# A change to a kernel

A Trainium2 kernel in raw Bass. Each change is traced through the code before it is run; then its result is given, and at the end why.

## The inputs

From the reference program:

~~~python
kernel_name = 'mk_adj_preln_d1_adj_r2_9de3f3'
_drawn_inputs = setup_inputs
def setup_inputs(seed: int=0):
    np.random.seed(seed)
    _w = jnp.asarray
    def _rec_inputs():
        import jax
        import jax.numpy as jnp
        _gk = jax.random.key(seed)
        x = -0.003407 + 1.001 * jax.random.normal(jax.random.fold_in(_gk, 1), (3327, 128), jnp.float32)
        _w = (1.0 + jnp.arange(3327, dtype=jnp.float32)) ** (-0.5)
        _w = _w / _w.mean()
        _pij = jnp.clip(0.00120228 * _w[:, None] * _w[None, :], 0.0, 1.0)
        _a = jax.random.uniform(jax.random.fold_in(_gk, 2), (3327, 3327)) < _pij
        _a = jnp.logical_or(_a, jnp.swapaxes(_a, -1, -2))
        _a = jnp.logical_or(_a, jnp.eye(3327, dtype=bool))
        _af = _a.astype(jnp.float32)
        _af = _af * jax.random.uniform(jax.random.fold_in(_gk, 3), (3327, 3327), jnp.float32, 0.05, 1)
        adj = _af
        return (x, adj)
    x, adj = _rec_inputs()
    def _L0_gnn_setup():
        import jax, jax.numpy as jnp
        import numpy as np
        N = 512
        IN_DIM = 128
        OUT_DIM = 128
        HEADS = 4
        def _gatv2_head(x, A_shape, w1, w2, a, Wlin):
            x1 = x @ w1
            x2 = x @ w2
            E = jax.nn.leaky_relu(x1[:, None, :] + x2[None, :, :], negative_slope=0.01)
            s = E @ a
            s = jnp.tanh(s / 8.0) * 8.0
            s = jnp.exp(s) * A_shape
            s = s / jnp.sum(s, axis=-1, keepdims=True)
            out = s @ x @ Wlin.T
            return jax.nn.leaky_relu(out, negative_slope=0.01)
        key = jax.random.key(seed)
        ks = jax.random.split(key, 7)
        x = jax.random.normal(ks[0], (N, IN_DIM), dtype=jnp.float32)
        A_shape = jax.random.uniform(ks[1], (N, N), dtype=jnp.float32)
        w1 = jax.random.normal(ks[2], (HEADS, IN_DIM, OUT_DIM), dtype=jnp.float32)
        w2 = jax.random.normal(ks[3], (HEADS, IN_DIM, OUT_DIM), dtype=jnp.float32)
        a = jax.random.normal(ks[4], (HEADS, OUT_DIM), dtype=jnp.float32)
        Wlin = jax.random.normal(ks[5], (HEADS, OUT_DIM, IN_DIM), dtype=jnp.float32) * (1.0 / np.sqrt(IN_DIM))
        w = jax.random.normal(ks[6], (OUT_DIM * HEADS, OUT_DIM), dtype=jnp.float32)
        return {'x': x, 'A_shape': A_shape, 'w1': w1, 'w2': w2, 'a': a, 'Wlin': Wlin, 'w': w}
    _L0_gnn_all = _L0_gnn_setup()
    _L0_gnn_in = {k: v for k, v in _L0_gnn_all.items() if k in ('w1', 'w2', 'a', 'Wlin', 'w')}
    del _L0_gnn_all
    return {'x': x, 'adj': adj, 'L0_gnn_w1': _L0_gnn_in['w1'], 'L0_gnn_w2': _L0_gnn_in['w2'], 'L0_gnn_a': _L0_gnn_in['a'], 'L0_gnn_Wlin': _L0_gnn_in['Wlin'], 'L0_gnn_w': _L0_gnn_in['w']}
def setup_inputs(seed=0):
    import zlib
    import numpy as np
    out = dict(_drawn_inputs(seed))
    spreads = {}
    factors = {}
    for name, (base, spread) in spreads.items():
        noise = np.random.default_rng([zlib.crc32(name.encode()), seed]).standard_normal(out[name].shape)
        drawn = base * np.exp(spread * noise) if base else spread * noise
        out[name] = jnp.asarray(drawn.astype(out[name].dtype))
    for name, factor in factors.items():
        out[name] = (out[name] * factor).astype(out[name].dtype)
    return out
~~~

## The kernel

This version passes the check below. Parts that the changes do not touch are left out, as marked.

~~~python
import concourse.bass as bass
from concourse import mybir
from contextlib import ExitStack
P = 128
def gatv2_kernel(nc, x, adj, w1, w2, a, wlin, w, out):
    f32, bf16 = mybir.dt.float32, mybir.dt.bfloat16
    u32, i32 = mybir.dt.uint32, mybir.dt.int32
    ALU, ACT, AX = mybir.AluOpType, mybir.ActivationFunctionType, mybir.AxisListType
    N, D = x.shape
    H = w1.shape[0]
    HD = H * D
    NB = (N + P - 1) // P
    LAST = N - P
    SEG = 8
    SW = (N + SEG - 1) // SEG
    NP = SEG * SW
    TOP = 8
    CAND = SEG * TOP
    RANKS = CAND // TOP
    PAIR = 2 * TOP
    REC = 20
    R_COL, R_KEYF, R_KEYU, R_BLK = 8, 16, 17, 18
    FIRST = 1
    CAP = FIRST + NB * P * RANKS * (SW // TOP)
    FILLERS = 5
    FAR = float(1 << 22)
    XW = HD + H
    TW = HD + H + D
    SLOPE = 0.01
    EPS = 1e-5
    ROUND = float(1 << 23)
    LO = 4
    assert NB % 2 == 0 and NB <= 32 and SW % TOP == 0 and CAP + FILLERS * P < FAR
    x1_dram = nc.dram_tensor("x1_table", (NB * P, XW), f32).ap()
    x2h_dram = nc.dram_tensor("x2h_table", (N, TW), f32).ap()
    list_dram = nc.dram_tensor("unit_list", (CAP + FILLERS * P, REC), f32).ap()
    ctx = ExitStack()
    with ctx:
        def sb(name, shape, dt):
            return ctx.enter_context(nc.sbuf_tensor(name, shape, dt))
        def pb(name, shape):
            return ctx.enter_context(nc.psum_tensor(name, shape, f32))
        def sem(name):
            return ctx.enter_context(nc.semaphore(name))
        ident = sb("ident", [P, P], f32)
        before = sb("before", [P, P], bf16)
        ones = sb("ones", [P, P], bf16)
        zeros = sb("zeros", [P, HD], bf16)
# ... lines 49 to 66 left out
        wlinT = sb("wlinT", [P, H, P], f32)
        w_sb = sb("w_sb", [P, H, P], f32)
        x_all = sb("x_all", [P, NB, D], f32)
# ... lines 70 to 74 left out
        adj_t = [sb(f"adj_t{v}", [P, NP], f32) for v in range(2)]
# ... lines 76 to 78 left out
        C_NEG, C_ROW, C_SEG = SEG, SEG + 1, SEG + 2
# ... lines 80 to 84 left out
        B_LO, M_LO, B_HI, M_HI, PER = range(5)
# ... lines 86 to 88 left out
        c_val = sb("c_val", [P, SEG, TOP], f32)
        c_idx = sb("c_idx", [P, SEG, TOP], u32)
        c_col = sb("c_col", [P, CAND], f32)
        key = sb("key", [P, CAND], f32)
# ... lines 93 to 98 left out
        top = sb("top", [P, 2, TOP], f32)
        match = sb("match", [P, PAIR, CAND], f32)
        far_top = sb("far_top", [P, 2, TOP], f32)
        rec_out = sb("rec_out", [P, 2, REC], f32)
# ... lines 103 to 112 left out
        rec = [sb(f"rec{u}", [P, REC], f32) for u in range(2)]
        adj_w = [sb(f"adj_w{u}", [P, TOP], f32) for u in range(2)]
        row_key = [sb(f"row_key{u}", [P, REC - R_KEYF], f32) for u in range(2)]
        ends = [sb(f"ends{u}", [1, 4], i32) for u in range(2)]
        x1_g = [sb(f"x1_g{u}", [P, XW], f32) for u in range(2)]
        g = [sb(f"g{u}", [P, TOP, TW], f32) for u in range(2)]
        h_g = [sb(f"h_g{u}", [P, TOP, D], f32) for u in range(2)]
# ... lines 120 to 127 left out
        onehot = [sb(f"onehot{z}", [P, P], f32) for z in range(2)]
        acc = sb("acc", [P, NB, HD + H], f32)
        x_norm = diag[:, 0:NB, :]
        x_sq = acc[:, :, 0:D]
        sign_dump = g[0][:].rearrange("p s c -> p (s c)")[:, 0:NP]
        den_inv = sb("den_inv", [P, 2, H], f32)
        y_t = sb("y_t", [P, 2, D], f32)
        mean_h = g[0][:].rearrange("p s c -> p (s c)")[:, 0:2 * HD].rearrange("p (v c) -> p v c", v=2)
        mean_hT = g[0][:].rearrange("p s c -> p (s c)")[:, 2 * HD:4 * HD]
        relu_T = g[1][:].rearrange("p s c -> p (s c)")[:, 0:2 * HD]
        leaky_T = g[1][:].rearrange("p s c -> p (s c)")[:, 2 * HD:4 * HD]
        banks = [pb(f"bank{i}", [P, 1024]) for i in range(4)]
        ps_t = banks[0][:, 0:512]
        ps_x1 = banks[0][:, 512:1024]
        ps_x2 = banks[1][:, 0:512]
        ps_xa = banks[1][:, 512:1024]
        ps_pos = banks[2][:, 0:512]
        ps_unit = banks[2][:, 512:1024]
        ps_row = [banks[3], banks[0]]
        s_x = sem("x_in")
        s_w = sem("weights_in")
        s_const = sem("constants_set")
        s_token = {e: sem(f"token_{e}") for e in ("sp", "act", "pe", "dve", "pool")}
# ... lines 151 to 174 left out
        s_rec_out = sem("records_out")
# ... lines 176 to 179 left out
        s_rec = [sem(f"records_in{u}") for u in range(2)]
        s_adj_w = [sem(f"adj_weights_in{u}") for u in range(2)]
        s_keys = [sem(f"row_keys_in{u}") for u in range(2)]
# ... lines 183 to 185 left out
        s_max_hi = sem("max_of_last_slots")
# ... lines 187 to 191 left out
        s_diag = sem("diagonals_ready")
# ... lines 193 to 198 left out
        s_mean = sem("means_ready")
        s_meanT_ps = sem("meansT_in_psum")
        s_meanT = sem("meansT_copied")
        s_lin_ps = sem("wlin_product_in_psum")
        s_relu = sem("relu_out_ready")
        s_lin = sem("leaky_out_ready")
        s_y_ps = sem("w_product_in_psum")
        s_y = sem("y_ready")
        s_out = sem("y_out")
        s_y_free = sem("y_left")
        RANGE_STEPS = 9
        SETUP_CONST = 14
        SETUP_W = 5 * 16
        def wait_turn(eng, who, s, value):
            eng.wait_ge(s, value)
            eng.sem_inc(s_token[who])
        def first_row(b):
            is_last = (b + (32 - (NB - 1))) >> 5
            row = b * P - is_last * (NB * P - N)
            return row.with_bounds(min_val=0, max_val=LAST)
        def next_block(k):
            return (k + 1).with_bounds(min_val=1, max_val=NB - 1)
        def tile_pairs(eng):
            n_units = eng.value_load(n_list[0:1, 0:1], min_val=0, max_val=CAP)
            n_tiles = (n_units + (P - 1)) >> 7
            return eng.snap((n_tiles + 3) >> 1)
        block = ctx.enter_context(nc.Block())
        @block.sync
        def _(sp):
            sp.dma_start(x_all[:, 0:NB - 1, :], x[0:(NB - 1) * P, :].rearrange("(b p) d -> p b d", p=P)).then_inc(s_x, 16)
            sp.dma_start(x_all[:, NB - 1, :], x[LAST:N, :]).then_inc(s_x, 16)
            sp.dma_start(w1_sb[:].rearrange("p (h o) -> p h o", h=H), w1.rearrange("h i o -> i h o")).then_inc(s_w, 16)
            sp.dma_start(w2_sb[:].rearrange("p (h o) -> p h o", h=H), w2.rearrange("h i o -> i h o")).then_inc(s_w, 16)
            sp.dma_start(a_sb[:], a.rearrange("(z h) o -> z (h o)", z=1).to_broadcast((P, HD))).then_inc(s_w, 16)
            sp.dma_start(wlin_sb[:], wlin.rearrange("h o i -> o h i")).then_inc(s_w, 16)
            sp.dma_start(w_sb[:], w.rearrange("(h o) n -> o h n", h=H)).then_inc(s_w, 16)
            with sp.Fori(0, NB // 2) as i:
                for v in range(2):
                    wait_turn(sp, "sp", s_adj_free, i * 2 + v + 1)
                    sp.dma_start(adj_t[v][:, 0:N], adj[bass.ds(first_row(i * 2 + v), P), :]).then_inc(s_adj[v], 16)
            sp.wait_ge(s_list, 1)
            n_pairs = tile_pairs(sp)
            for u in range(2):
                if u == 1:
                    sp.sem_inc(s_adj_w[u], 16)
                sp.sem_inc(s_keys[u], 32)
            sp.dma_start(rec[0][:], list_dram[FIRST:FIRST + P, :]).then_inc(s_rec[0], 16)
            with sp.Fori(0, n_pairs) as i:
                for u in range(2):
                    t = i * 2 + u
                    wait_turn(sp, "sp", s_max_hi, t + 1)
                    sp.dma_start(rec[1 - u][:], list_dram[bass.ds((t + 1) * P + FIRST, P), :]).then_inc(s_rec[1 - u], 16)
                    wait_turn(sp, "sp", s_prob, t + 1)
                    sp.dma_start(adj_w[u][:], list_dram[bass.ds(t * P + FIRST, P), 0:TOP]).then_inc(s_adj_w[u], 16)
                    wait_turn(sp, "sp", s_tile, t + 1)
                    sp.dma_start(row_key[u][:], list_dram[bass.ds(t * P + FIRST, P), R_KEYF:REC]).then_inc(s_keys[u], 16)
                    sp.dma_start(ends[u][:].bitcast(f32).rearrange("o (e z) -> o e z", z=2),
                                 list_dram[bass.ds(t * P + FIRST - 1, 2, P), R_BLK:REC]
                                 .rearrange("(o e) z -> o e z", o=1)).then_inc(s_keys[u], 16)
            for u in range(2):
                wait_turn(sp, "sp", s_rec[u], n_pairs * 16 + 16 * (1 - u))
                wait_turn(sp, "sp", s_adj_w[u], n_pairs * 16 + 16 * u)
                wait_turn(sp, "sp", s_keys[u], n_pairs * 32 + 32)
            with sp.Fori(0, NB // 2) as i:
                wait_turn(sp, "sp", s_y, i + 1)
                for v in range(2):
                    sp.dma_start(out[bass.ds(first_row(i * 2 + v), P), :], y_t[:, v, :]).then_inc(s_out, 16)
                    wait_turn(sp, "sp", s_out, (i * 2 + v + 1) * 16)
                sp.sem_inc(s_y_free, 1)
            sp.wait_ge(s_out, NB * 16)
        @block.gpsimd
        def _(pool):
            def const(ins):
                ins.then_inc(s_const, 1)
            def iota(t, pattern, base=0, mult=0):
                return pool.iota(t, pattern, base=base, channel_multiplier=mult, allow_small_or_imprecise_dtypes=True)
            const(pool.memset(ident[:], 0.0))
# ... lines 276 to 322 left out
                pool.memset(ends[u][:], 0)
                pool.memset(unit_den[u][:], 0.0)
            for z in range(2):
                pool.dma_start(list_dram[0:1, z * (REC // 2):(z + 1) * (REC // 2)],
                               zeros[0:1, 0:REC].bitcast(f32)).then_inc(s_rec_out, 16)
            with pool.Fori(0, NB // 2) as i:
                for v in range(2):
                    b = i * 2 + v
                    wait_turn(pool, "pool", s_row_cnt, b + 1)
                    pool.partition_all_reduce(most[v][:], count_max[v][:], P,
                                              bass.bass_isa.ReduceOp.max).then_inc(s_range, 1)
                    wait_turn(pool, "pool", s_range, b * RANGE_STEPS + 1)
                    pool.tensor_tensor(n_steps[0][:], most[v][0:1, :], per_step[:], ALU.mult).then_inc(s_range, 1)
# ... lines 336 to 380 left out
            def gather(u, slots, s):
                for k in slots:
                    pool.indirect_dma_start(g[u][:, k, :], None, x2h_dram, bass.IndirectOffsetOnAxis(
                        ap=rec[u][:, R_COL + k:R_COL + k + 1].bitcast(u32), axis=0), bounds_check=N - 1,
                        oob_is_err=False).then_inc(s, 16)
            def gather_lo(u):
                pool.indirect_dma_start(x1_g[u][:], None, x1_dram, bass.IndirectOffsetOnAxis(
                    ap=rec[u][:, R_KEYU:R_KEYU + 1].bitcast(u32), axis=0), bounds_check=NB * P - 1,
                    oob_is_err=False).then_inc(s_g_lo[u], 16)
                gather(u, range(LO), s_g_lo[u])
# ... lines 391 to 405 left out
        def _(act):
# ... lines 407 to 415 left out
            with act.Fori(0, NB // 2) as i:
                for v in range(2):
# ... lines 418 to 441 left out
                    wait_turn(act, "act", s_tab_out[1 - v], i * 32 + 32)
                    act.dma_start(x1_dram[bass.ds(b * P, P), :], x1_t[v][:]).then_inc(s_tab_out[v], 16)
                    act.dma_start(x2h_dram[bass.ds(first_row(b), P), :], x2h_t[v][:]).then_inc(s_tab_out[v], 16)
            act.wait_ge(s_list, 1)
            n_pairs = tile_pairs(act)
            with act.Fori(0, n_pairs) as i:
                for u in range(2):
                    t = i * 2 + u
                    wait_turn(act, "act", s_unit_ps, t + 1)
                    nc.scalar.activation(unit_sum[:], ps_unit, ACT.Copy).then_inc(s_unit, 1)
                    wait_turn(act, "act", s_g_lo[u], (i + 1) * (16 * (LO + 1)))
                    wait_turn(act, "act", s_g_hi[u], (i + 1) * (16 * (TOP - LO)))
                    nc.scalar.activation(h_g[u][:], g[u][:, :, XW:TW], ACT.Copy).then_inc(s_h_g, 1)
                    wait_turn(act, "act", s_prob, t + 2)
                    for k in range(TOP):
                        for h in range(H):
                            last = nc.scalar.activation(diag[:, k * H + h, :], ident[:], ACT.Copy,
                                                        scale=prob[:, k, h:h + 1])
                        last.then_inc(s_diag, 1)
                    wait_turn(act, "act", s_score, t + 2)
                    nc.scalar.activation(e_tanh[:], score[:].rearrange("p s h -> p (s h)"), ACT.Tanh, scale=0.125)
                    act.drain()
                    nc.scalar.activation(e_exp[:], e_tanh[:], ACT.Exp, scale=8.0).then_inc(s_exp, 1)
            def copy_means(i):
                for v in range(2):
                    wait_turn(act, "act", s_meanT_ps, i * 2 + v + 1)
                    nc.scalar.activation(
                        mean_hT.rearrange("p (h v r) -> p h v r", h=H, v=2)[:, :, v, :],
                        (ps_t if v == 0 else ps_x1).rearrange("p (h r) -> p h r", h=H), ACT.Copy).then_inc(s_meanT, 1)
            def relu(i):
                wait_turn(act, "act", s_lin_ps, i + 1)
                nc.scalar.activation(relu_T, banks[1][:], ACT.Relu, scale=1.0 - SLOPE).then_inc(s_relu, 1)
            copy_means(0)
            with act.Fori(0, NB // 2 - 1) as i:
                relu(i)
                copy_means(i + 1)
            relu(NB // 2 - 1)
        @block.tensor
        def _(pe):
            pe.wait_ge(s_const, SETUP_CONST)
            pe.wait_ge(s_w, SETUP_W)
            for h in range(H):
                last = nc.tensor.transpose(ps_x1[:, h * P:(h + 1) * P], wlin_sb[:, h, :], ident[:])
            last.then_inc(s_wlinT_ps, 1)
            nc.tensor.matmul(ps_unit, zeros[:, 0:P], zeros[:], start=True, stop=True).then_inc(s_unit_ps, 1)
            pe.wait_ge(s_wlinT, 1)
# ... lines 488 to 508 left out
            def to_rows(n, z=0):
                if z == 0:
                    wait_turn(pe, "pe", s_row_used, n + 1)
                wait_turn(pe, "pe", s_hot, n + 1)
                nc.tensor.matmul(ps_row[z][:, 0:HD], onehot[z][:], unit_sum[:], start=True, stop=True)
                nc.tensor.matmul(ps_row[z][:, HD:HD + H], onehot[z][:], unit_den[u][:], start=True,
                                 stop=True).then_inc(s_row, 1)
            with pe.Fori(0, n_pairs) as i:
                for u in range(2):
                    t = i * 2 + u
                    wait_turn(pe, "pe", s_keys[u], i * 32 + 32)
                    lo = pe.value_load(ends[u][0:1, 0:1], min_val=0, max_val=NB - 1)
                    hi = pe.value_load(ends[u][0:1, 2:3], min_val=0, max_val=NB - 1)
                    wait_turn(pe, "pe", s_unit, t + 1)
                    to_rows(t + lo)
                    with pe.If(hi > lo):
# ... lines 525 to 528 left out
                    for k in range(TOP):
                        wait_turn(pe, "pe", s_diag, t * TOP + (TOP + k + 1))
                        for h in range(H):
                            last = nc.tensor.matmul(ps_unit[:, h * P:(h + 1) * P], diag[:, k * H + h, :],
                                                    h_g[1 - u][:, k, :], start=(k == 0 and h == 0),
                                                    stop=(k == TOP - 1), skip_group_check=True)
                    last.then_inc(s_unit_ps, 1)
            def means_transposed(i):
                wait_turn(pe, "pe", s_mean, i + 1)
                for v in range(2):
                    for h in range(H):
                        last = nc.tensor.transpose((ps_t if v == 0 else ps_x1)[:, h * P:(h + 1) * P],
                                                   mean_h[:, v, h * P:(h + 1) * P], ident[:])
                    last.then_inc(s_meanT_ps, 1)
            def times_wlin(i):
                wait_turn(pe, "pe", s_meanT, i * 2 + 2)
                for h in range(H):
                    last = nc.tensor.matmul(banks[1][:, 2 * h * P:2 * (h + 1) * P], wlinT[:, h, :],
                                            mean_hT[:, 2 * h * P:2 * (h + 1) * P], start=True, stop=True)
                last.then_inc(s_lin_ps, 1)
            def times_w(i):
                wait_turn(pe, "pe", s_lin, i + 1)
                for v in range(2):
                    for h in range(H):
                        last = nc.tensor.matmul(ps_pos[:, v * P:(v + 1) * P],
                                                leaky_T[:, (2 * h + v) * P:(2 * h + v + 1) * P], w_sb[:, h, :],
                                                start=(h == 0), stop=(h == H - 1))
                last.then_inc(s_y_ps, 1)
            means_transposed(0)
            with pe.Fori(0, NB // 2 - 1) as i:
                times_wlin(i)
                means_transposed(i + 1)
                times_w(i)
            times_wlin(NB // 2 - 1)
            times_w(NB // 2 - 1)
        @block.vector
        def _(dve):
            V = nc.vector
            V.memset(x1_g[0][:], 0.0).then_inc(s_row_used, 1)
            V.memset(x1_g[1][:], 0.0).then_inc(s_max_hi, 1)
            V.memset(base[:], float(FIRST)).then_inc(s_prob, 1)
            V.memset(onehot[0][:], 0.0).then_inc(s_y_free, 1)
            V.memset(prob[:], 0.0).then_inc(s_score, 1)
            V.memset(score[:], 0.0).then_inc(s_h_g, 1)
            V.memset(linear[:], 0.0).then_inc(s_exp, 1)
            V.memset(n_unit[:], 0.0).then_inc(s_diag, TOP)
            dve.wait_ge(s_x, 32)
            V.tensor_reduce(row_sum[:], x_all[:], AX.X, ALU.add)
# ... lines 577 to 600 left out
            def search(v, between=None, meanwhile=None):
                for s in range(SEG):
                    V.max(c_val[:, s, :], adj_t[v][:, s:NP:SEG])
                    if between and s == SEG // 4:
                        between()
                dve.drain()
                for s in range(SEG):
                    V.max_index(c_idx[:, s, :], c_val[:, s, :], adj_t[v][:, s:NP:SEG])
                loaded = meanwhile() if meanwhile else None
                dve.drain()
                return loaded
            def count_units(n):
                V.scalar_tensor_tensor(c_col[:], c_idx[:].rearrange("p s e -> p (s e)"), float(SEG),
                                       seg_no[:].rearrange("p s e -> p (s e)"), ALU.mult, ALU.add)
                V.tensor_scalar(nonzero[:], c_val[:].rearrange("p s e -> p (s e)"), 0.0, 0.0, ALU.not_equal,
                                ALU.add, accum_out=n_cand[:])
                dve.drain()
                V.tensor_tensor(key[:], nonzero[:], c_col[:], ALU.mult)
                V.tensor_scalar(unit_flag[:], thresh[:], n_cand[:], 0.0, ALU.is_lt, ALU.add, accum_out=n_unit[:])
                V.scalar_tensor_tensor(far_pos[:], thresh[:], n_cand[:], far8[:], ALU.is_ge, ALU.mult)
                dve.drain()
                V.tensor_copy(n_unit16[:], n_unit[:]).then_inc(s_units, 1)
            def record_pair(m, q, n):
# ... lines 624 to 633 left out
                dve.drain()
                V.max(top[:, 1, :], keys_left[:])
                dve.drain()
                V.tensor_scalar(far_top[:], top[:], 0.0, FAR, ALU.is_equal, ALU.mult)
                dve.drain()
                wait_turn(dve, "dve", s_rec_left, m + 1)
                V.scalar_tensor_tensor(rec_out[:, :, R_COL:R_KEYF].bitcast(u32), far_top[:], -1.0, top[:],
                                       ALU.add, ALU.add)
                if isinstance(q, int):
                    wait_turn(dve, "dve", s_pos_ps, n + 1)
                    V.tensor_tensor(base_row[:], base[:], ps_pos[:, 0:1], ALU.add)
                    V.tensor_tensor(base[:], base[:], ps_pos[:, 1:2], ALU.add)
                    dve.drain()
                    V.scalar_tensor_tensor(pos_all[:], far_pos[:], base_row[:], rank_no[:], ALU.add, ALU.add)
                    dve.drain()
                for k in range(2):
                    for e in range(TOP):
                        V.scalar_tensor_tensor(match[:, k * TOP + e, :], key[:], top[:, k, e:e + 1],
                                               c_val[:].rearrange("p s e -> p (s e)"), ALU.is_equal, ALU.mult,
                                               accum_out=rec_out[:, k, e:e + 1])
                V.tensor_copy(pos[:], pos_all[:, 0:2] if isinstance(q, int) else pos_all[:, bass.ds(q * 2, 2)])
                dve.drain().then_inc(s_scatter, 1)
            def record_units(n, m, per_batch):
                count_units(n)
                record_pair(m, 0, n)
                with dve.If(per_batch > 1):
                    with dve.Fori(1, per_batch) as q:
                        record_pair(m + q, q, n)
# ... lines 662 to 664 left out
                    def row_maxima():
                        wait_turn(dve, "dve", s_cnt, b + 1)
                        V.tensor_reduce(counts[v][:, C_SEG:C_SEG + 1], counts[v][:, 0:C_ROW], AX.X, ALU.max)
                        dve.drain()
                        V.scalar_tensor_tensor(count_max[v][:], counts[v][:, C_ROW:C_SEG + 1], 1.0, limits[:],
                                               ALU.max, ALU.min).then_inc(s_row_cnt, 1)
                    def load_range():
                        wait_turn(dve, "dve", s_cum, b + 1)
                        return (dve.value_load(cum[v][0:1, B_LO:B_LO + 1], min_val=0, max_val=CAP),
                                dve.value_load(cum[v][0:1, B_HI:B_HI + 1], min_val=1, max_val=CAP),
                                dve.value_load(cum[v][0:1, M_LO:M_LO + 1], min_val=0, max_val=CAP),
                                dve.value_load(cum[v][0:1, PER:PER + 1], min_val=1, max_val=RANKS // 2))
# ... lines 677 to 692 left out
            def half(u, lo, hi, what):
                z = g[u][:, lo:hi, 0:HD]
                if what == "max":
                    return V.tensor_tensor(z, z, x1_g[u][:, None, 0:HD].to_broadcast((P, hi - lo, HD)), ALU.max)
                if what == "mult":
                    return V.tensor_tensor(z, z, a_sb[:, None, :].to_broadcast((P, hi - lo, HD)), ALU.mult)
                return V.tensor_reduce(score[:, lo:hi, :], z.rearrange("p s (h d) -> p s h d", h=H), AX.X, ALU.add)
            def mark_rows(k, z=0):
                V.scalar_tensor_tensor(onehot[z][:], col_no[:], block_row[:, bass.ds(k, 1)],
                                       row_key[u][:, 0:1].to_broadcast((P, P)), ALU.add, ALU.is_equal).then_inc(s_hot, 1)
            def add_rows(n, k, z=0):
                wait_turn(dve, "dve", s_row, n + 1)
                V.tensor_tensor(acc[:, k, :], acc[:, k, :], ps_row[z][:, 0:HD + H], ALU.add).then_inc(s_row_used, 1)
            with dve.Fori(0, n_pairs) as i:
                for u in range(2):
                    t = i * 2 + u
                    wait_turn(dve, "dve", s_g_lo[u], (i + 1) * (16 * (LO + 1)))
                    half(u, 0, LO, "max").then_inc(s_max_lo, 1)
                    wait_turn(dve, "dve", s_keys[u], i * 32 + 32)
                    lo = dve.value_load(ends[u][0:1, 0:1], min_val=0, max_val=NB - 1)
                    hi = dve.value_load(ends[u][0:1, 2:3], min_val=0, max_val=NB - 1)
                    wait_turn(dve, "dve", s_exp, t + 1)
                    wait_turn(dve, "dve", s_adj_w[1 - u], (i + 1) * 16)
                    wait_turn(dve, "dve", s_diag, t * TOP + TOP)
                    V.tensor_tensor(prob[:], e_exp[:].rearrange("p (s h) -> p s h", h=H),
                                    adj_w[1 - u][:, :, None].to_broadcast((P, TOP, H)), ALU.mult)
# ... lines 719 to 736 left out
                                add_rows(t + k, k)
                    dve.drain().then_inc(s_tile, 1)
                    half(u, LO, TOP, "sum")
                    wait_turn(dve, "dve", s_mul_lo, t + 1)
                    half(u, 0, LO, "sum")
                    dve.drain()
                    V.tensor_tensor(score[:], score[:], linear[:], ALU.add).then_inc(s_score, 1)
            wait_turn(dve, "dve", s_g_lo[0], n_pairs * (16 * (LO + 1)) + 16 * (LO + 1))
            wait_turn(dve, "dve", s_g_hi[0], n_pairs * (16 * (TOP - LO)) + 16 * (TOP - LO))
            dve.drain()
            def means(i):
                pair = acc[:, bass.ds(i * 2, 2), :]
                V.reciprocal(den_inv[:], pair[:, :, HD:HD + H])
                dve.drain()
                for v in range(2):
                    V.tensor_tensor(mean_h[:, v, :].rearrange("p (h d) -> p h d", h=H),
                                    pair[:, v, 0:HD].rearrange("p (h d) -> p h d", h=H),
                                    den_inv[:, v, :, None].to_broadcast((P, H, D)), ALU.mult)
                dve.drain().then_inc(s_mean, 1)
            def leaky(i):
                wait_turn(dve, "dve", s_relu, i + 1)
                V.scalar_tensor_tensor(leaky_T, banks[1][:], SLOPE, relu_T, ALU.mult, ALU.add).then_inc(s_lin, 1)
            def result(i):
                wait_turn(dve, "dve", s_y_free, i + 1)
                wait_turn(dve, "dve", s_y_ps, i + 1)
                V.tensor_tensor(y_t[:], ps_pos[:, 0:2 * D].rearrange("p (v d) -> p v d", v=2),
                                x_all[:, bass.ds(i * 2, 2), :], ALU.add).then_inc(s_y, 1)
            means(0)
            with dve.Fori(0, NB // 2 - 1) as i:
                leaky(i)
                means(i + 1)
                result(i)
            leaky(NB // 2 - 1)
            result(NB // 2 - 1)
_INS = ["x", "adj", "L0_gnn_w1", "L0_gnn_w2", "L0_gnn_a", "L0_gnn_Wlin", "L0_gnn_w"]
def kernel(**inputs):
    import numpy as _np
    import concourse.bacc as _bacc
    from concourse import mybir as _mybir
    from concourse.bass_utils import run_bass_kernel_spmd as _run
    nc = _bacc.Bacc("TRN2", target_bir_lowering=False, num_devices=1)
    arrays, args = {}, []
    for name in _INS:
        arr = _np.ascontiguousarray(inputs[name])
        arrays[f"in_{name}"] = arr
        args.append(nc.dram_tensor(f"in_{name}", arr.shape, _mybir.dt.from_np(arr.dtype), kind="ExternalInput").ap())
    args.append(nc.dram_tensor("out_0", inputs["x"].shape, _mybir.dt.float32, kind="ExternalOutput").ap())
    gatv2_kernel(nc, *args)
    r = _run(nc, [arrays], core_ids=[0])
    return r.results[0]["out_0"]
~~~

## The check

Each version is built for the chip and then run in the instruction-level simulator with its race detector on. The run must end, and the outputs must be finite and agree with the reference within bounds. A version can fail by a data race, a semaphore race, a deadlock, NaN or inf, wrong values, a read of memory that it has not written, or a refusal by the build. The simulator fills memory that was never written with NaN and refuses most reads of bytes that still belong to an earlier tile.

## Change 1, to the kernel above

~~~diff
--- before.py
+++ after.py
@@ -20,20 +20,21 @@
     PAIR = 2 * TOP
     REC = 20
     R_COL, R_KEYF, R_KEYU, R_BLK = 8, 16, 17, 18
-    FIRST = 1
+    FIRST = P + 1
     CAP = FIRST + NB * P * RANKS * (SW // TOP)
-    FILLERS = 5
+    FILLERS = 6
     FAR = float(1 << 22)
     XW = HD + H
     TW = HD + H + D
     SLOPE = 0.01
     EPS = 1e-5
     ROUND = float(1 << 23)
+    COPY_AFTER, WLIN_AFTER, RELU_AFTER = 1, 2, 4
     LO = 4
     assert NB % 2 == 0 and NB <= 32 and SW % TOP == 0 and CAP + FILLERS * P < FAR
     x1_dram = nc.dram_tensor("x1_table", (NB * P, XW), f32).ap()
     x2h_dram = nc.dram_tensor("x2h_table", (N, TW), f32).ap()
-    list_dram = nc.dram_tensor("unit_list", (CAP + FILLERS * P, REC), f32).ap()
+    list_dram = nc.dram_tensor("unit_list", (CAP + (FILLERS + 2) * P, REC), f32).ap()
     ctx = ExitStack()
     with ctx:
         def sb(name, shape, dt):
@@ -113,7 +114,7 @@
         rec = [sb(f"rec{u}", [P, REC], f32) for u in range(2)]
         adj_w = [sb(f"adj_w{u}", [P, TOP], f32) for u in range(2)]
         row_key = [sb(f"row_key{u}", [P, REC - R_KEYF], f32) for u in range(2)]
-        ends = [sb(f"ends{u}", [1, 4], i32) for u in range(2)]
+        ends = [sb(f"ends{u}", [1, 6], i32) for u in range(2)]
         x1_g = [sb(f"x1_g{u}", [P, XW], f32) for u in range(2)]
         g = [sb(f"g{u}", [P, TOP, TW], f32) for u in range(2)]
         h_g = [sb(f"h_g{u}", [P, TOP, D], f32) for u in range(2)]
@@ -130,12 +131,12 @@
         x_norm = diag[:, 0:NB, :]
         x_sq = acc[:, :, 0:D]
         sign_dump = g[0][:].rearrange("p s c -> p (s c)")[:, 0:NP]
-        den_inv = sb("den_inv", [P, 2, H], f32)
-        y_t = sb("y_t", [P, 2, D], f32)
-        mean_h = g[0][:].rearrange("p s c -> p (s c)")[:, 0:2 * HD].rearrange("p (v c) -> p v c", v=2)
-        mean_hT = g[0][:].rearrange("p s c -> p (s c)")[:, 2 * HD:4 * HD]
-        relu_T = g[1][:].rearrange("p s c -> p (s c)")[:, 0:2 * HD]
-        leaky_T = g[1][:].rearrange("p s c -> p (s c)")[:, 2 * HD:4 * HD]
+        den_inv = sb("den_inv", [P, H], f32)
+        y_t = sb("y_t", [P, D], f32)
+        mean_h = adj_t[0][:, 0:HD]
+        mean_hT = adj_t[0][:, HD:2 * HD]
+        relu_T = adj_t[0][:, 2 * HD:3 * HD]
+        leaky_T = adj_t[0][:, 3 * HD:4 * HD]
         banks = [pb(f"bank{i}", [P, 1024]) for i in range(4)]
         ps_t = banks[0][:, 0:512]
         ps_x1 = banks[0][:, 512:1024]
@@ -144,6 +145,9 @@
         ps_pos = banks[2][:, 0:512]
         ps_unit = banks[2][:, 512:1024]
         ps_row = [banks[3], banks[0]]
+        ps_meanT = banks[1][:, 0:HD]
+        ps_lin = banks[1][:, HD:2 * HD]
+        ps_y = banks[2][:, 0:D]
         s_x = sem("x_in")
         s_w = sem("weights_in")
         s_const = sem("constants_set")
@@ -205,7 +209,6 @@
         s_y_ps = sem("w_product_in_psum")
         s_y = sem("y_ready")
         s_out = sem("y_out")
-        s_y_free = sem("y_left")
         RANGE_STEPS = 9
         SETUP_CONST = 14
         SETUP_W = 5 * 16
@@ -222,6 +225,20 @@
             n_units = eng.value_load(n_list[0:1, 0:1], min_val=0, max_val=CAP)
             n_tiles = (n_units + (P - 1)) >> 7
             return eng.snap((n_tiles + 3) >> 1)
+        def load_ends(eng, u, n):
+            return [eng.value_load(ends[u][0:1, 2 * z:2 * z + 1], min_val=0, max_val=NB - 1) for z in range(n)]
+        def all_but_last(eng, begin, end, step):
+            with eng.If(end - begin > 1):
+                with eng.Fori(begin, end - 1) as k:
+                    step(k, k + 1)
+        def only_last(eng, begin, end, step):
+            with eng.If(end > begin):
+                done = end.with_bounds(min_val=1, max_val=NB - 1)
+                step((done - 1).with_bounds(min_val=0, max_val=NB - 2), done)
+        def from_then_on(eng, step):
+            begin = eng.value_load(ends[0][0:1, 0:1], min_val=0, max_val=NB - 1)
+            with eng.Fori(begin, NB) as k:
+                step(k, k + 1)
         block = ctx.enter_context(nc.Block())
         @block.sync
         def _(sp):
@@ -236,36 +253,41 @@
                 for v in range(2):
                     wait_turn(sp, "sp", s_adj_free, i * 2 + v + 1)
                     sp.dma_start(adj_t[v][:, 0:N], adj[bass.ds(first_row(i * 2 + v), P), :]).then_inc(s_adj[v], 16)
+            def store(k, done):
+                wait_turn(sp, "sp", s_y, done)
+                wait_turn(sp, "sp", s_out, done * 16)
+                sp.dma_start(out[bass.ds(first_row(k), P), :], y_t[:]).then_inc(s_out, 16)
             sp.wait_ge(s_list, 1)
             n_pairs = tile_pairs(sp)
             for u in range(2):
                 if u == 1:
                     sp.sem_inc(s_adj_w[u], 16)
                 sp.sem_inc(s_keys[u], 32)
-            sp.dma_start(rec[0][:], list_dram[FIRST:FIRST + P, :]).then_inc(s_rec[0], 16)
+                sp.dma_start(rec[u][:], list_dram[FIRST + u * P:FIRST + (u + 1) * P, :]).then_inc(s_rec[u], 16)
+            sp.sem_inc(s_out, 16)
             with sp.Fori(0, n_pairs) as i:
                 for u in range(2):
                     t = i * 2 + u
-                    wait_turn(sp, "sp", s_max_hi, t + 1)
-                    sp.dma_start(rec[1 - u][:], list_dram[bass.ds((t + 1) * P + FIRST, P), :]).then_inc(s_rec[1 - u], 16)
                     wait_turn(sp, "sp", s_prob, t + 1)
                     sp.dma_start(adj_w[u][:], list_dram[bass.ds(t * P + FIRST, P), 0:TOP]).then_inc(s_adj_w[u], 16)
+                    wait_turn(sp, "sp", s_keys[u], i * 32 + 32)
+                    begin, end = load_ends(sp, u, 2)
+                    all_but_last(sp, begin, end, store)
+                    wait_turn(sp, "sp", s_max_hi, t + 2)
+                    sp.dma_start(rec[u][:], list_dram[bass.ds((t + 2) * P + FIRST, P), :]).then_inc(s_rec[u], 16)
+                    wait_turn(sp, "sp", s_diag, t * TOP + (TOP + 1))
                     wait_turn(sp, "sp", s_tile, t + 1)
                     sp.dma_start(row_key[u][:], list_dram[bass.ds(t * P + FIRST, P), R_KEYF:REC]).then_inc(s_keys[u], 16)
                     sp.dma_start(ends[u][:].bitcast(f32).rearrange("o (e z) -> o e z", z=2),
-                                 list_dram[bass.ds(t * P + FIRST - 1, 2, P), R_BLK:REC]
+                                 list_dram[bass.ds(t * P + (FIRST - 1 - P), 3, P), R_BLK:REC]
                                  .rearrange("(o e) z -> o e z", o=1)).then_inc(s_keys[u], 16)
+                    only_last(sp, begin, end, store)
             for u in range(2):
-                wait_turn(sp, "sp", s_rec[u], n_pairs * 16 + 16 * (1 - u))
+                wait_turn(sp, "sp", s_rec[u], n_pairs * 16 + 16)
                 wait_turn(sp, "sp", s_adj_w[u], n_pairs * 16 + 16 * u)
                 wait_turn(sp, "sp", s_keys[u], n_pairs * 32 + 32)
-            with sp.Fori(0, NB // 2) as i:
-                wait_turn(sp, "sp", s_y, i + 1)
-                for v in range(2):
-                    sp.dma_start(out[bass.ds(first_row(i * 2 + v), P), :], y_t[:, v, :]).then_inc(s_out, 16)
-                    wait_turn(sp, "sp", s_out, (i * 2 + v + 1) * 16)
-                sp.sem_inc(s_y_free, 1)
-            sp.wait_ge(s_out, NB * 16)
+            from_then_on(sp, store)
+            sp.wait_ge(s_out, NB * 16 + 16)
         @block.gpsimd
         def _(pool):
             def const(ins):
@@ -323,8 +345,7 @@
                 pool.memset(ends[u][:], 0)
                 pool.memset(unit_den[u][:], 0.0)
             for z in range(2):
-                pool.dma_start(list_dram[0:1, z * (REC // 2):(z + 1) * (REC // 2)],
-                               zeros[0:1, 0:REC].bitcast(f32)).then_inc(s_rec_out, 16)
+                pool.dma_start(list_dram[z * P:z * P + 1, :], zeros[0:1, 0:2 * REC].bitcast(f32)).then_inc(s_rec_out, 16)
             with pool.Fori(0, NB // 2) as i:
                 for v in range(2):
                     b = i * 2 + v
@@ -442,6 +463,12 @@
                     wait_turn(act, "act", s_tab_out[1 - v], i * 32 + 32)
                     act.dma_start(x1_dram[bass.ds(b * P, P), :], x1_t[v][:]).then_inc(s_tab_out[v], 16)
                     act.dma_start(x2h_dram[bass.ds(first_row(b), P), :], x2h_t[v][:]).then_inc(s_tab_out[v], 16)
+            def copy_mean(k, done):
+                wait_turn(act, "act", s_meanT_ps, done)
+                nc.scalar.activation(mean_hT, ps_meanT, ACT.Copy).then_inc(s_meanT, 1)
+            def relu(k, done):
+                wait_turn(act, "act", s_lin_ps, done)
+                nc.scalar.activation(relu_T, ps_lin, ACT.Relu, scale=1.0 - SLOPE).then_inc(s_relu, 1)
             act.wait_ge(s_list, 1)
             n_pairs = tile_pairs(act)
             with act.Fori(0, n_pairs) as i:
@@ -452,30 +479,25 @@
                     wait_turn(act, "act", s_g_lo[u], (i + 1) * (16 * (LO + 1)))
                     wait_turn(act, "act", s_g_hi[u], (i + 1) * (16 * (TOP - LO)))
                     nc.scalar.activation(h_g[u][:], g[u][:, :, XW:TW], ACT.Copy).then_inc(s_h_g, 1)
+                    wait_turn(act, "act", s_keys[u], i * 32 + 32)
+                    begin, end = load_ends(act, u, 2)
+                    all_but_last(act, begin, end, lambda k, done: (copy_mean(k, done), relu(k, done)))
                     wait_turn(act, "act", s_prob, t + 2)
                     for k in range(TOP):
                         for h in range(H):
                             last = nc.scalar.activation(diag[:, k * H + h, :], ident[:], ACT.Copy,
                                                         scale=prob[:, k, h:h + 1])
                         last.then_inc(s_diag, 1)
+                        if k == COPY_AFTER:
+                            only_last(act, begin, end, copy_mean)
+                        if k == RELU_AFTER:
+                            only_last(act, begin, end, relu)
                     wait_turn(act, "act", s_score, t + 2)
                     nc.scalar.activation(e_tanh[:], score[:].rearrange("p s h -> p (s h)"), ACT.Tanh, scale=0.125)
                     act.drain()
                     nc.scalar.activation(e_exp[:], e_tanh[:], ACT.Exp, scale=8.0).then_inc(s_exp, 1)
-            def copy_means(i):
-                for v in range(2):
-                    wait_turn(act, "act", s_meanT_ps, i * 2 + v + 1)
-                    nc.scalar.activation(
-                        mean_hT.rearrange("p (h v r) -> p h v r", h=H, v=2)[:, :, v, :],
-                        (ps_t if v == 0 else ps_x1).rearrange("p (h r) -> p h r", h=H), ACT.Copy).then_inc(s_meanT, 1)
-            def relu(i):
-                wait_turn(act, "act", s_lin_ps, i + 1)
-                nc.scalar.activation(relu_T, banks[1][:], ACT.Relu, scale=1.0 - SLOPE).then_inc(s_relu, 1)
-            copy_means(0)
-            with act.Fori(0, NB // 2 - 1) as i:
-                relu(i)
-                copy_means(i + 1)
-            relu(NB // 2 - 1)
+            wait_turn(act, "act", s_keys[0], n_pairs * 32 + 32)
+            from_then_on(act, lambda k, done: (copy_mean(k, done), relu(k, done)))
         @block.tensor
         def _(pe):
             pe.wait_ge(s_const, SETUP_CONST)
@@ -513,12 +535,34 @@
                 nc.tensor.matmul(ps_row[z][:, 0:HD], onehot[z][:], unit_sum[:], start=True, stop=True)
                 nc.tensor.matmul(ps_row[z][:, HD:HD + H], onehot[z][:], unit_den[u][:], start=True,
                                  stop=True).then_inc(s_row, 1)
+            def mean_transposed(k, done):
+                wait_turn(pe, "pe", s_mean, done)
+                for h in range(H):
+                    last = nc.tensor.transpose(ps_meanT[:, h * P:(h + 1) * P], mean_h[:, h * P:(h + 1) * P], ident[:])
+                last.then_inc(s_meanT_ps, 1)
+            def times_wlin(k, done):
+                wait_turn(pe, "pe", s_meanT, done)
+                for h in range(H):
+                    last = nc.tensor.matmul(ps_lin[:, h * P:(h + 1) * P], wlinT[:, h, :],
+                                            mean_hT[:, h * P:(h + 1) * P], start=True, stop=True)
+                last.then_inc(s_lin_ps, 1)
+            def times_w(k, done):
+                wait_turn(pe, "pe", s_lin, done)
+                for h in range(H):
+                    last = nc.tensor.matmul(ps_y, leaky_T[:, h * P:(h + 1) * P], w_sb[:, h, :],
+                                            start=(h == 0), stop=(h == H - 1))
+                last.then_inc(s_y_ps, 1)
+            def whole_block(k, done):
+                mean_transposed(k, done)
+                times_wlin(k, done)
+                times_w(k, done)
             with pe.Fori(0, n_pairs) as i:
                 for u in range(2):
                     t = i * 2 + u
                     wait_turn(pe, "pe", s_keys[u], i * 32 + 32)
-                    lo = pe.value_load(ends[u][0:1, 0:1], min_val=0, max_val=NB - 1)
-                    hi = pe.value_load(ends[u][0:1, 2:3], min_val=0, max_val=NB - 1)
+                    begin, lo, hi = load_ends(pe, u, 3)
+                    all_but_last(pe, begin, lo, whole_block)
+                    only_last(pe, begin, lo, mean_transposed)
                     wait_turn(pe, "pe", s_unit, t + 1)
                     to_rows(t + lo)
                     with pe.If(hi > lo):
@@ -532,42 +576,19 @@
                             last = nc.tensor.matmul(ps_unit[:, h * P:(h + 1) * P], diag[:, k * H + h, :],
                                                     h_g[1 - u][:, k, :], start=(k == 0 and h == 0),
                                                     stop=(k == TOP - 1), skip_group_check=True)
+                        if k == WLIN_AFTER:
+                            only_last(pe, begin, lo, times_wlin)
                     last.then_inc(s_unit_ps, 1)
-            def means_transposed(i):
-                wait_turn(pe, "pe", s_mean, i + 1)
-                for v in range(2):
-                    for h in range(H):
-                        last = nc.tensor.transpose((ps_t if v == 0 else ps_x1)[:, h * P:(h + 1) * P],
-                                                   mean_h[:, v, h * P:(h + 1) * P], ident[:])
-                    last.then_inc(s_meanT_ps, 1)
-            def times_wlin(i):
-                wait_turn(pe, "pe", s_meanT, i * 2 + 2)
-                for h in range(H):
-                    last = nc.tensor.matmul(banks[1][:, 2 * h * P:2 * (h + 1) * P], wlinT[:, h, :],
-                                            mean_hT[:, 2 * h * P:2 * (h + 1) * P], start=True, stop=True)
-                last.then_inc(s_lin_ps, 1)
-            def times_w(i):
-                wait_turn(pe, "pe", s_lin, i + 1)
-                for v in range(2):
-                    for h in range(H):
-                        last = nc.tensor.matmul(ps_pos[:, v * P:(v + 1) * P],
-                                                leaky_T[:, (2 * h + v) * P:(2 * h + v + 1) * P], w_sb[:, h, :],
-                                                start=(h == 0), stop=(h == H - 1))
-                last.then_inc(s_y_ps, 1)
-            means_transposed(0)
-            with pe.Fori(0, NB // 2 - 1) as i:
-                times_wlin(i)
-                means_transposed(i + 1)
-                times_w(i)
-            times_wlin(NB // 2 - 1)
-            times_w(NB // 2 - 1)
+                    only_last(pe, begin, lo, times_w)
+            wait_turn(pe, "pe", s_keys[0], n_pairs * 32 + 32)
+            from_then_on(pe, whole_block)
         @block.vector
         def _(dve):
             V = nc.vector
             V.memset(x1_g[0][:], 0.0).then_inc(s_row_used, 1)
             V.memset(x1_g[1][:], 0.0).then_inc(s_max_hi, 1)
             V.memset(base[:], float(FIRST)).then_inc(s_prob, 1)
-            V.memset(onehot[0][:], 0.0).then_inc(s_y_free, 1)
+            V.memset(onehot[0][:], 0.0)
             V.memset(prob[:], 0.0).then_inc(s_score, 1)
             V.memset(score[:], 0.0).then_inc(s_h_g, 1)
             V.memset(linear[:], 0.0).then_inc(s_exp, 1)
@@ -634,8 +655,12 @@
                 dve.drain()
                 V.max(top[:, 1, :], keys_left[:])
                 dve.drain()
+                V.tensor_tensor(match[:], top[:].rearrange("p k e -> p (k e)")[:, :, None].to_broadcast((P, PAIR, CAND)),
+                                key[:, None, :].to_broadcast((P, PAIR, CAND)), ALU.is_equal)
                 V.tensor_scalar(far_top[:], top[:], 0.0, FAR, ALU.is_equal, ALU.mult)
                 dve.drain()
+                V.tensor_tensor(match[:], match[:], c_val[:].rearrange("p (z s) e -> p z (s e)", z=1)
+                                .to_broadcast((P, PAIR, CAND)), ALU.mult)
                 wait_turn(dve, "dve", s_rec_left, m + 1)
                 V.scalar_tensor_tensor(rec_out[:, :, R_COL:R_KEYF].bitcast(u32), far_top[:], -1.0, top[:],
                                        ALU.add, ALU.add)
@@ -645,12 +670,8 @@
                     V.tensor_tensor(base[:], base[:], ps_pos[:, 1:2], ALU.add)
                     dve.drain()
                     V.scalar_tensor_tensor(pos_all[:], far_pos[:], base_row[:], rank_no[:], ALU.add, ALU.add)
-                    dve.drain()
-                for k in range(2):
-                    for e in range(TOP):
-                        V.scalar_tensor_tensor(match[:, k * TOP + e, :], key[:], top[:, k, e:e + 1],
-                                               c_val[:].rearrange("p s e -> p (s e)"), ALU.is_equal, ALU.mult,
-                                               accum_out=rec_out[:, k, e:e + 1])
+                dve.drain()
+                V.tensor_reduce(rec_out[:, :, 0:TOP], match[:].rearrange("p (k e) c -> p k e c", k=2), AX.X, ALU.add)
                 V.tensor_copy(pos[:], pos_all[:, 0:2] if isinstance(q, int) else pos_all[:, bass.ds(q * 2, 2)])
                 dve.drain().then_inc(s_scatter, 1)
             def record_units(n, m, per_batch):
@@ -703,14 +724,34 @@
             def add_rows(n, k, z=0):
                 wait_turn(dve, "dve", s_row, n + 1)
                 V.tensor_tensor(acc[:, k, :], acc[:, k, :], ps_row[z][:, 0:HD + H], ALU.add).then_inc(s_row_used, 1)
+            def average(k, done):
+                V.reciprocal(den_inv[:], acc[:, bass.ds(k, 1), HD:HD + H].rearrange("p z h -> p (z h)"))
+                dve.drain()
+                V.tensor_tensor(mean_h.rearrange("p (h d) -> p h d", h=H),
+                                acc[:, bass.ds(k, 1), 0:HD].rearrange("p z (h d) -> p (z h) d", h=H),
+                                den_inv[:, :, None].to_broadcast((P, H, D)), ALU.mult)
+                dve.drain().then_inc(s_mean, 1)
+            def leaky(k, done):
+                wait_turn(dve, "dve", s_relu, done)
+                V.scalar_tensor_tensor(leaky_T, ps_lin, SLOPE, relu_T, ALU.mult, ALU.add).then_inc(s_lin, 1)
+            def result(k, done):
+                wait_turn(dve, "dve", s_y_ps, done)
+                wait_turn(dve, "dve", s_out, done * 16)
+                V.tensor_tensor(y_t[:], ps_y, x_all[:, bass.ds(k, 1), :].rearrange("p z d -> p (z d)"),
+                                ALU.add).then_inc(s_y, 1)
+            def whole_block(k, done):
+                average(k, done)
+                leaky(k, done)
+                result(k, done)
             with dve.Fori(0, n_pairs) as i:
                 for u in range(2):
                     t = i * 2 + u
                     wait_turn(dve, "dve", s_g_lo[u], (i + 1) * (16 * (LO + 1)))
                     half(u, 0, LO, "max").then_inc(s_max_lo, 1)
                     wait_turn(dve, "dve", s_keys[u], i * 32 + 32)
-                    lo = dve.value_load(ends[u][0:1, 0:1], min_val=0, max_val=NB - 1)
-                    hi = dve.value_load(ends[u][0:1, 2:3], min_val=0, max_val=NB - 1)
+                    begin, lo, hi = load_ends(dve, u, 3)
+                    all_but_last(dve, begin, lo, whole_block)
+                    only_last(dve, begin, lo, average)
                     wait_turn(dve, "dve", s_exp, t + 1)
                     wait_turn(dve, "dve", s_adj_w[1 - u], (i + 1) * 16)
                     wait_turn(dve, "dve", s_diag, t * TOP + TOP)
@@ -737,37 +778,17 @@
                                 add_rows(t + k, k)
                     dve.drain().then_inc(s_tile, 1)
                     half(u, LO, TOP, "sum")
+                    only_last(dve, begin, lo, leaky)
                     wait_turn(dve, "dve", s_mul_lo, t + 1)
                     half(u, 0, LO, "sum")
                     dve.drain()
                     V.tensor_tensor(score[:], score[:], linear[:], ALU.add).then_inc(s_score, 1)
+                    only_last(dve, begin, lo, result)
             wait_turn(dve, "dve", s_g_lo[0], n_pairs * (16 * (LO + 1)) + 16 * (LO + 1))
             wait_turn(dve, "dve", s_g_hi[0], n_pairs * (16 * (TOP - LO)) + 16 * (TOP - LO))
             dve.drain()
-            def means(i):
-                pair = acc[:, bass.ds(i * 2, 2), :]
-                V.reciprocal(den_inv[:], pair[:, :, HD:HD + H])
-                dve.drain()
-                for v in range(2):
-                    V.tensor_tensor(mean_h[:, v, :].rearrange("p (h d) -> p h d", h=H),
-                                    pair[:, v, 0:HD].rearrange("p (h d) -> p h d", h=H),
-                                    den_inv[:, v, :, None].to_broadcast((P, H, D)), ALU.mult)
-                dve.drain().then_inc(s_mean, 1)
-            def leaky(i):
-                wait_turn(dve, "dve", s_relu, i + 1)
-                V.scalar_tensor_tensor(leaky_T, banks[1][:], SLOPE, relu_T, ALU.mult, ALU.add).then_inc(s_lin, 1)
-            def result(i):
-                wait_turn(dve, "dve", s_y_free, i + 1)
-                wait_turn(dve, "dve", s_y_ps, i + 1)
-                V.tensor_tensor(y_t[:], ps_pos[:, 0:2 * D].rearrange("p (v d) -> p v d", v=2),
-                                x_all[:, bass.ds(i * 2, 2), :], ALU.add).then_inc(s_y, 1)
-            means(0)
-            with dve.Fori(0, NB // 2 - 1) as i:
-                leaky(i)
-                means(i + 1)
-                result(i)
-            leaky(NB // 2 - 1)
-            result(NB // 2 - 1)
+            wait_turn(dve, "dve", s_keys[0], n_pairs * 32 + 32)
+            from_then_on(dve, whole_block)
 _INS = ["x", "adj", "L0_gnn_w1", "L0_gnn_w2", "L0_gnn_a", "L0_gnn_Wlin", "L0_gnn_w"]
 def kernel(**inputs):
     import numpy as _np
~~~

### Trace

1. The diff, in order.
 - Constants: `FIRST` 1 to 129, `FILLERS` 5 to 6, `list_dram` to `CAP + 8 * P` rows; `COPY_AFTER`, `WLIN_AFTER`, `RELU_AFTER` are new.
 - `ends[u]` grows to [1, 6]; `den_inv`, `y_t` shrink to one block.
 - `mean_h`, `mean_hT`, `relu_T`, `leaky_T` become four 512-column slices of `adj_t[0]`.
 - `ps_meanT`, `ps_lin` (both in `banks[1]`) and `ps_y` (in `banks[2]`) are named; `s_y_free` goes.
 - Helpers `load_ends`, `all_but_last`, `only_last`, `from_then_on`.
 - SP: both `rec` tiles load up front, then tile t+2 into `rec[u]`; stores move into the loop; `s_out` starts at 16.
 - Pool: zero records at rows 0 and 128.
 - ACT, PE, DVE: the epilogue becomes per-block steps in the tile loop.
 - DVE `record_pair`: sixteen fused instructions become two broadcasts and a reduction.

2. Sizes. N=3327, NB=26, NP=3328, HD=512. The slices end at column 2048 of 3328. `banks[i]` is 4 KiB per partition, two PSUM banks: `ps_meanT` and `ps_lin` occupy different banks; `ps_y` lies in the bank beside `ps_unit`. SBUF shrinks overall.

3. Which blocks are finished? Tile j occupies rows 129+128j to 256+128j. Iteration t's DMA reads rows 128t, 128t+128, 128t+256, the last rows of tiles t-2, t-1 and t. These values are used at t+2. So at t, `begin`, `lo`, `hi` are the last blocks of tiles t-4, t-3, t-2. Tile t-2 is accumulated at t, so blocks below `lo` ended at t-1. `begin..lo-1` is precisely the new set, and the next iteration's `begin` is this `lo`: no gap, no repeat. At t=0 and 1 `ends` is the memset zero; t=2 and 3 read rows 0 and 128, zeroed by `list_dram[z * P:z * P + 1, :]`. Forty bf16 zeros bitcast to the twenty f32 required.

4. Do the reads run past the list? `n_pairs = (n_tiles+3)>>1`, so t+2 is at most n_tiles+4; rows end at 129+128(n_tiles+5). With n_units counting records only, records plus fillers end at 129+n_units+768, which covers it since n_units > 128(n_tiles-1). The static bound is 129+CAP+127+640 = CAP+896, below CAP+1024. The lines writing `n_list` and the fillers are left out; if `n_list` included the offset 129, one more filler tile could be needed. Printed lines do not show that; it stays a residual.

5. Semaphores on SP. `s_rec[0]` and `s_rec[1]` get 16 at the start, then 16 per pair, so tile t is still reached at 16(i+1); the end waits for `n_pairs * 16 + 16` on both. Reload waits `s_max_hi` t+2: initial 1 plus maxima through tile t, hence its gathers have landed. Does this wait deadlock? Tile t's record was loaded two iterations earlier, and the row keys needed at t came from t-2. Nothing printed before that maximum needs the SP work behind the wait.

6. Overwrite of `ends[u]`. SP loads it itself. ACT loads before its diagonals, and `s_diag` at 8t+9 is initial 8, eight for each of t iterations, plus one from iteration t. DVE loads before `s_tile`; PE loads before `to_rows`, whose `s_row` DVE's `add_rows` consumes before `s_tile`. All four readers are covered.

7. `s_out`: SP adds 16. `result` for block 0 waits 16, `store` waits `s_y` 1 and `s_out` 16, then the DMA makes 32. Block 1 waits 32; the last store reaches 26·16+16 = 432, the final wait. One output DMA is in flight, so the partial completions the Trainium skill describes for DMA semaphores cannot fill another's wait. Row 3199, shared by blocks 24 and 25, has ordered writes. Also `y_t` is not overwritten while being stored.

8. Deadlock inside a tile with one completed block. DVE `average` precedes `prob`; PE transposes before `to_rows`. ACT emits diagonals 0 and 1, then `copy_mean`; PE consumes 0 and 1, then `times_wlin`; ACT emits 2 to 4, then `relu`; DVE `leaky` waits for it after the high sum; PE finishes its products, increments `s_unit_ps`, then `times_w`; DVE `result` follows `s_score`. Every awaited producer precedes its waiter's dependency, so the graph is acyclic here.

9. Several blocks, `end - begin > 1`: each engine runs complete steps in the same k order. ACT first waits for `s_unit_ps` t+1 (previous PE iteration) and tile t's gathers. DVE has already incremented `s_max_lo`. Could a high gather depend on later DVE work? Pool's loop is left out; nothing printed shows it. SP's stores in the same place are preceded by `adj_w` issue and do not hold these gathers. The `only_last` step then takes k=end-1, done=end, continuing counts of one per block.

10. Data reuse. Could `average` of k+1 overwrite `mean_h` under a transpose? It follows `result` of k, which waited for `s_y_ps`, after the whole PE chain. The same chain covers `leaky_T`, `ps_lin`, `ps_y`; ACT's `mean_hT` reuse follows a new PE transpose, after the old multiply in program order, and PE matmuls complete in order on the tensor-engine page of the Trainium skill. `relu_T` of k+1 follows the drained `average` after `leaky`. `acc` writes of the preceding tile are drained at `s_tile`.

11. First use of `adj_t[0]`: phase-one DMA, DVE search and ACT work precede the main loop; `average` is reached no earlier than t=3, after DVE has waited on main-loop ACT `s_exp`. Old `banks[1]` users on ACT likewise precede PE's earlier `s_unit` waits. `banks[0]`, still a `ps_row`, is no longer used for means. `times_wlin` interrupts the `ps_unit` group but starts in another bank, so under the skill's zero-region rule it does not clear that group.

12. `record_pair`: [P,16,64] compare follows the drain of `top`; multiply follows another drain; the unconditional drain precedes the reduction. For dynamic q this drain is no longer inside the `isinstance` branch. The result [P,2,8] matches `rec_out`. `s_rec_left` is waited before writing it; the final drain protects `match` for the next pair. Each row sums the same products as before. Lines 624 to 633 are left out, but the compared `key` and `top` are not written between the new and old positions.

13. Operands: `ds(k,1)` with merged size-one dimensions has 4, 512 and 128 elements as the outputs require; the merge names only a unit dimension. Each DVE instruction has at most one PSUM tensor, and SBUF operands start at partition zero.

14. The tail: after `n_pairs*32+32` on `s_keys[0]`, `begin` is the last block of tile 2·n_pairs-4, exactly where iteration 2·n_pairs-1 stopped. All tiles through 2·n_pairs-3, at least n_tiles-1, are accumulated. All engines finish through block 25.

15. Forecast: a pass. The riskiest access is the in-loop rewrite of `ends[u]`, now read by four engines; `wait_turn(sp, "sp", s_diag, t * TOP + (TOP + 1))` with `s_tile` closes it. The residuals are the unseen filler count and Pool ordering.

Verdict before the run: it passes the check (chance of passing: 76 in 100).

### Result

The version passed the check.

## Why change 1 passed

A near version failed with a data race:

~~~text
RaceCondition: Single-core race (core 0)
WRITE(ends0) without proper synchronization with prior op READ(ends0) which is Activation_sequencer instruction #915, but this WRITE is only synchronized with Activation_sequencer instructions through #907. The current op is SDMA packets on HWDGE queue of SP (qSPDynamicHW) engines 0,1,2 (#38 on engine 0).
Prior Instruction I-1071 : ACT TensorLoad out=[R[Activation_tmp_load_ends0_1070]] in=[dt.int32@ends0_set:[[6, 1], [1, 1]]] 
[cut]
~~~

From that version to this one:

~~~diff
--- before.py
+++ after.py
@@ -276,4 +276,5 @@
                     wait_turn(sp, "sp", s_max_hi, t + 2)
                     sp.dma_start(rec[u][:], list_dram[bass.ds((t + 2) * P + FIRST, P), :]).then_inc(s_rec[u], 16)
+                    wait_turn(sp, "sp", s_diag, t * TOP + (TOP + 1))
                     wait_turn(sp, "sp", s_tile, t + 1)
                     sp.dma_start(row_key[u][:], list_dram[bass.ds(t * P + FIRST, P), R_KEYF:REC]).then_inc(s_keys[u], 16)
~~~

The tightest place is the rewrite of `ends[u]`. This change makes ACT read `begin, end = load_ends(act, u, 2)` in each tile step, and SP overwrites the same tile by DMA later in that step. ACT's load is followed by its diagonals, so the first `last.then_inc(s_diag, 1)` of step t is proof that the load is done. `s_diag` starts at 8, gains 8 per finished step, and so reaches 8t+9 only after that load. SP's `wait_turn(sp, "sp", s_diag, t * TOP + (TOP + 1))` waits for exactly that.

The near version lacks this one line. Its remaining `wait_turn(sp, "sp", s_tile, t + 1)` covers DVE, and PE through `s_row` in `add_rows`, but DVE itself waits only for `t * TOP + TOP`, ACT's previous step. The message fits: the `ends0` write from SP's HWDGE queue is unordered with ACT's TensorLoad, sequencer instruction #915, and synchronised only through #907. Engines 0,1,2 match the `ends` DMA's outer dimension of 3. SP's own loads precede the write in program order.

The deciding rule, that a DMA rewrite must wait for the progress of every reader on another engine, comes from the code and the message.

On a chip. No chip run of this version is shown, and a pass in the simulator leaves that open.

The trace in hindsight. The forecast was right; step 6 decided it, counting `s_diag` to 8t+9, and step 15 named the same line. Step 8 is false: "PE consumes 0 and 1, then `times_wlin`". `WLIN_AFTER` is 2 and the call follows the matmuls of k=2, so PE consumes 0, 1 and 2 first. The order stays acyclic: ACT emits 2 after `copy_mean` and does not wait for `s_lin_ps` until after diagonal 4. Steps 4 and 9 left doubts on left-out lines (the filler count and Pool's gather order); the pass settles both for this input in the simulator. Step 12 also worked around the left-out part of `record_pair`.

To carry over. When a change gives another engine a read of a buffer that DMA rewrites each loop step, check that the issuing queue waits for an increment placed after that engine's read in the same step. A semaphore from another engine helps only if that engine waited for this read, directly or through other engines.
